# A change to a kernel

A Trainium2 kernel in Tile for eight cores. Each change is traced through the code before it is run; then its result is given, and at the end why.

## The inputs

From the reference program:

~~~python
kernel_name = 'mk_flamingo_gated_d1_seqx_r2_3cc987'
~~~

The reference program's inputs, by name, type and shape, before any split over the cores:

~~~text
x: bfloat16 [8, 512, 1024]
ctx_2048: bfloat16 [8, 512, 1024]
g_xattn: bfloat16 [1]
g_ffn: bfloat16 [1]
L0_xattn_time_decay: bfloat16 [1024]
L0_xattn_time_first: bfloat16 [1024]
L0_ffn_w1: bfloat16 [4096, 1024]
L0_ffn_b1: bfloat16 [4096]
L0_ffn_w2: bfloat16 [1024, 4096]
L0_ffn_b2: bfloat16 [1024]
~~~

## The kernel

This version passes the check below. Parts that the changes do not touch are left out, as marked.

~~~python
import math
from contextlib import ExitStack
from concourse import bass, mybir
from concourse.libnrt import PhysicalAddress, get_dma_mask_from_physical, logical_to_physical_core_id
from concourse.masks import make_identity
F = mybir.dt.float32
FR = mybir.dt.float32r
B = mybir.dt.bfloat16
H = mybir.dt.float16
ACT = mybir.ActivationFunctionType
OP = mybir.AluOpType
AX = mybir.AxisListType.X
ENG = mybir.EngineType
EIGHT = ("core_a", "core_b", "hbm")
GROUPS = [list(range(8))]
MAGIC = 1536.0
# ... lines 17 to 26 left out
def kernel(tc, ins, outs):
    nc = tc.nc
    with nc.allow_low_precision(reason="float32r, fp16 and bf16 intermediates"):
        with tc.manual_schedule(engines={ENG.PE, ENG.DVE, ENG.Activation}):
            _body(tc, nc, ins, outs[0])
def _body(tc, nc, ins, out):
# ... lines 33 to 35 left out
    with ExitStack() as st:
        P = st.enter_context(tc.sbuf_pool(name="persist", bufs=1))
        PB = st.enter_context(tc.sbuf_pool(name="pb", bufs=2))
        PS = st.enter_context(tc.psum_pool(name="ps", bufs=2))
        def bank(shape, dt, name, tag):
            return PS.tile(shape, dt, name=name, tag=tag)
        st1 = ExitStack()
        S1 = st1.enter_context(tc.sbuf_pool(name="s1", bufs=1, side="right"))
# ... lines 44 to 50 stand in the diff
        b2b = P.tile([128, 1024], B, name="b2b")
        for a in (0, 2, 1, 3):
            sy.dma_start(out=x[:, a, :], in_=x_in[a * 128 : (a + 1) * 128, :])
        sy.dma_start(out=gb[:, 0:1], in_=ins["g_xattn"][:].partition_broadcast(128))
        sy.dma_start(out=gb[:, 1:2], in_=ins["g_ffn"][:].partition_broadcast(128))
        sy.dma_start(out=pack[0:32, :], in_=ins["L0_ffn_b1"].rearrange("(a p) -> a p", p=128))
        sy.dma_start(out=pack[32:40, :], in_=ins["L0_xattn_time_decay"].rearrange("(a p) -> a p", p=128))
        sy.dma_start(out=pack[40:48, :], in_=ins["L0_xattn_time_first"].rearrange("(a p) -> a p", p=128))
        sy.dma_start(out=w1[:, 0, :], in_=w1_in[0:128, :])
        sy.dma_start(out=ctx[:], in_=c_in.rearrange("(a p) c -> p a c", p=128))
        sy.dma_start(out=w1[:, 1:4, :], in_=w1_in[128:512, :].rearrange("(a p) c -> p a c", p=128))
        own = (sy.partition_id() // 4) * 2048
        sy.dma_start(out=w2[:, 0:2048], in_=w2_in[:, bass.ds(own, 2048)])
        sy.dma_start(out=w2[:, 2048:4096], in_=w2_in[:, bass.ds(2048 - own, 2048)])
        sy.dma_start(out=b2b[:], in_=ins["L0_ffn_b2"][:].partition_broadcast(128))
        idf = P.tile([128, 128], F, name="idf")
        make_identity(nc, idf[:])
        onf = P.tile([128, 128], F, name="onf")
        g.memset(onf[:], 1.0)
        cst = P.tile([128, 4], F, name="cst")
# ... lines 71 to 78 stand in the diff
        mnb = S1.tile([128, 128], B, name="mnb")
        wrm = S1.tile([128, 512], B, name="wrm")
# ... lines 81 to 86 stand in the diff
        v.memset(wrm[:], 0.0)
        dif = S1.tile([128, 129], B, name="dif")
        g.memset(dif[:], 0.0)
        g.affine_select(out=dif[:], in_=dif[:], compare_op=OP.not_equal, fill=1.0, base=0,
                        pattern=[[-1, 129]], channel_multiplier=1)
        g.affine_select(out=dif[:], in_=dif[:], compare_op=OP.not_equal, fill=-1.0, base=1,
                        pattern=[[-1, 129]], channel_multiplier=1)
        S = S1.tile([128, 8, 513], F, name="S")
        g.memset(S[:, :, 0:1], NEG)
        gg = S1.tile([128, 4, 513], F, name="gg")
        g.memset(gg[:, :, 0:1], 0.0)
        def warm(n, tag, after=False, src=wrm):
            if after:
                v.memset(wrm[:, 0:2], 0.0)
            wp = bank([128, 512], F, "wp", tag)
            for i in range(n):
                pe.matmul(wp[:], idb[:], src[:, 0:512], start=True, stop=True, skip_group_check=True)
        th = P.tile([128, 2], F, name="th")
        ngr = S1.tile([128, 128], FR, name="ngr")
        gih = S1.tile([128, 128], H, name="gih")
        s.preload_act_table_set("sigmoid_and_others")
        prm = P.tile([128, 48], F, name="prm")
        b1c, uc = prm[:, 0:32], prm[:, 40:48]
        wc = P.tile([128, 8], F, name="wc")
        ew = P.tile([128, 8], F, name="ew")
# ... lines 112 to 117 left out
        def bn(a):
# ... lines 119 to 121 left out
            v.tensor_scalar(ve[:, a : a + 1], mv[:, a, 1:2], 0.0, 1e-5, OP.max, OP.add)
        def rstd(a, n):
            s.activation(rs[:, a : a + n], ve[:, a : a + n], ACT.Ln)
            s.activation(rs[:, a : a + n], rs[:, a : a + n], ACT.Exp, scale=-0.5)
        def nmean(eng, a, n=1):
            eng.scalar_tensor_tensor(nm[:, a : a + n], mv[:, a : a + n, 0], -1.0, rs[:, a : a + n], OP.mult, OP.mult)
        s.activation(xn[:, 2], x[:, 2], ACT.Identity, accum_out=stats[:, 2, 0, 0:1])
        s.activation(xn[:, 2], x[:, 2], ACT.Square, accum_out=stats[:, 2, 0, 1:2])
        bn(0)
        g.tensor_tensor(rs[:, 0:1], ve[:, 0:1], cst[:, 1:2], OP.pow)
        g.tensor_scalar(nm[:, 0:1], mv[:, 0, 0:1], rs[:, 0:1], -1.0, OP.mult, OP.mult)
        g.tensor_scalar(xn[:, 0], x[:, 0], rs[:, 0:1], nm[:, 0:1], OP.mult, OP.add)
# ... lines 134 to 141 left out
        v.scalar_tensor_tensor(mv[:, 2, 1:2], stats[:, 2, 0, 1:2], 1.0 / 1024, stats[:, 2, 0, 2:3], OP.mult, OP.subtract)
        v.bn_aggr(mv[:, 3, :], stats[:, 3].rearrange("p j c -> p (j c)"))
        g.tensor_scalar(nm[:, 1:2], mv[:, 1, 0:1], rs[:, 1:2], -1.0, OP.mult, OP.mult)
        g.tensor_scalar(xn[:, 1], x[:, 1], rs[:, 1:2], nm[:, 1:2], OP.mult, OP.add)
        v.tensor_scalar(ve[:, 2:4], mv[:, 2:4, 1], 0.0, 1e-5, OP.max, OP.add)
        rstd(2, 2)
        pk = bank([128, 48], B, "pk", "st")
        pe.transpose(pk[:], pack[:], idb[0:48, 0:48])
        v.tensor_copy(prm[:], pk[:])
        nmean(v, 2)
        s.activation(xn[:, 2, 0:640], x[:, 2, 0:640], ACT.Identity, bias=nm[:, 2:3], scale=rs[:, 2:3])
        v.tensor_scalar(xn[:, 3], x[:, 3], mv[:, 3, 0:1], rs[:, 3:4], OP.subtract, OP.mult)
        v.tensor_scalar(xn[:, 2, 640:1024], x[:, 2, 640:1024], mv[:, 2, 0:1], rs[:, 2:3], OP.subtract, OP.mult)
        s.activation(wc[:], prm[:, 32:40], ACT.Exp)
# ... lines 156 to 163 stand in the diff
            v.tensor_reduce(sw[:, a, 0:1], w1[:, a, :], AX, OP.max, apply_absolute_value=True)
            v.tensor_scalar(sw[:, a, 0:1], sw[:, a, 0:1], 1.0 / QMAX, 1e-8, OP.mult, OP.max)
            v.reciprocal(sw[:, a, 1:2], sw[:, a, 0:1])
            wq[a] = q = PB.tile([128, 1024], H, name="q")
# ... lines 168 to 190 stand in the diff
                s.activation(wt[:], wq.pop(a)[:], ACT.Identity, bias=cst[:, 2:3])
# ... lines 192 to 203 stand in the diff
                          start=(a == 0), stop=(a == 3 and not more), skip_group_check=True)
        nkm = S1.tile([128, 8], F, name="nkm")
        nbs = S1.tile([128, 8], F, name="nbs")
        bg = S1.tile([128, 8], F, name="bg")
        eks, kps = {}, {}
        def kmat(c):
            kps[c] = kp = bank([128, 512], F, "kp", ("k", "k", "st")[c % 3])
# ... lines 211 to 213 left out
        def km(c):
            kp = kps.pop(c)
            v.tensor_reduce(nkm[:, c : c + 1], kp[:], AX, OP.max, negate=True)
            ek = R1.tile([128, 512], F, name="ek", bufs=4)
            s.activation(ek[:], kp[:], ACT.Exp, bias=nkm[:, c : c + 1])
            s.copy(kview(c).bitcast(F), kp[:].rearrange("p (a f) -> p a f", a=4))
            eks[c] = ek
        def sscan(c):
            v.tensor_tensor_scan(S[:, c, 1:513], ew[:, c : c + 1].to_broadcast([128, 512]), eks.pop(c)[:], 0.0,
                                 OP.mult, OP.add)
        def ln(c):
            s.activation(S[:, c, 1:513], S[:, c, 1:513], ACT.Ln, scale=float(2.0**28))
        sss, dvs, xps, dps, pps, sqs, stat, es = {}, {}, {}, {}, {}, {}, {}, {}
        x1 = P.tile([128, 8, 512], FR, name="x1")
        def dpm(c):
            g.tensor_tensor(kview(c).bitcast(F), kview(c).bitcast(F),
                            S[:, c, 0:512].rearrange("p (a f) -> p a f", a=4), OP.subtract)
        def gates(c):
            dp = kview(c).bitcast(F)
            gc = gg[:, c % 4, 1:513].rearrange("p (a f) -> p a f", a=4)
            s.activation(gc, dp, ACT.Sigmoid, bias=bg[:, c : c + 1], scale=-1.0)
            sss[c] = R1.tile([128, 512], F, name="ss", bufs=4)
            s.activation(sss[c][:].rearrange("p (a f) -> p a f", a=4), dp, ACT.Sigmoid, bias=nbs[:, c : c + 1], scale=-1.0)
        def dvm(c):
            dvs[c] = dv = bank([128, 512], F, "dv", "dv")
            for a in range(4):
                n = 129 if a < 3 else 128
                pe.matmul(dv[:, a * 128 : a * 128 + n], ctx[:, a, c * 128 : (c + 1) * 128], dif[:, 0:n],
                          start=(a == 0), stop=(a == 3), skip_group_check=True)
        def xpm(c):
            xps[c] = xp = bank([128, 512], F, "xp", ("xp", "xp", "k", "k")[c % 4])
            n = 0
            for a in range(4):
                for lhs, rhs in ((x, idb), (ctx, gih)):
                    pe.matmul(xp[:, a * 128 : (a + 1) * 128], lhs[:, a, c * 128 : (c + 1) * 128], rhs[:],
                              start=(n == 0), stop=False, skip_group_check=True)
                    n += 1
        def escan(c):
            es[c] = e = R1.tile([128, 512], F, name="e", bufs=3)
            v.tensor_tensor_scan(e[:], gg[:, c % 4, 0:512], dvs.pop(c)[:], 0.0, OP.mult, OP.add)
        def ppm(c):
            pps[c] = pp = R1.tile([128, 512], FR, name="pp")
            eng = g if c in POOL_PP else v
            eng.tensor_tensor(pp[:], es.pop(c)[:], sss.pop(c)[:], OP.mult)
        def xfm(c):
            pe.matmul(xps[c][:], ngr[:], pps.pop(c)[:], start=False, stop=True, skip_group_check=True)
        def x1c(c):
            xp = xps.pop(c)
            sqs[c] = sq = R1.tile([128, 512], B, name="sq", bufs=4)
            s.copy(x1[:, c], xp[:])
            if c in (4, 5, 7):
                s.activation(sq[:], xp[:], ACT.Square)
# ... lines 266 to 269 left out
        def stats2(c):
            if c == 0:
                stat[0] = bank([128, 512], F, "sm", "st")
                stat[1] = bank([128, 512], F, "sq_ps", "st")
            pe.matmul(stat[0][:], mnr[:], x1[:, c], start=(c == 0), stop=(c == 7), skip_group_check=True)
            pe.matmul(stat[1][:], mnb[:], sqs.pop(c)[:], start=(c == 0), stop=(c == 7), skip_group_check=True)
        POOL_PP = (2, 5)
        v.tensor_scalar(gih[:], idf[:], th[:, 0:1], None, OP.mult)
        v.tensor_scalar(ngr[:], idf[:], th[:, 0:1], -1.0, OP.mult, OP.mult)
# ... lines 279 to 281 left out
        for c in range(8):
# ... lines 283 to 295 left out
            if c == 6:
                warm(3, "st", True)
        warm(3, "st", True)
        sscan(7)
        ln(7)
        v.scalar_tensor_tensor(nbs[:], uc, C28, nkm[:], OP.add, OP.add)
        v.scalar_tensor_tensor(bg[:], wc[:], C28, nkm[:], OP.add, OP.add)
        v.tensor_scalar(nbs[:], nbs[:], -1.0, None, OP.mult)
        v.tensor_scalar(bg[:], bg[:], -1.0, None, OP.mult)
        warm(8, "st", True)
        w1_scale(0)
        s.preload_act_table_set("sigmoid_and_others")
        dpm(7)
        for i in range(9):
            if i < 8:
                gates(i)
            if 3 <= i < 8:
                x1c(i - 3)
            if i < 8:
                escan(i)
            if 1 <= i < 7:
                dvm(i + 1)
                xpm(i + 1)
            if i in (4, 5):
                stats2(i - 4)
            if 1 <= i < 9:
                ppm(i - 1)
                xfm(i - 1)
            if i == 1:
                q_clamp(0)
            if i >= 6:
                stats2(i - 4)
        ZT = ("xp", "xp", "dv", "dv", "k", "st", "k", "st")
        zs = {}
        def z_a(c):
            zs[c] = zp = bank([128, 512], F, "zp", ZT[c])
            pe.matmul(zp[:], idr[:], x1[:, c], start=True, stop=False, skip_group_check=True)
        x1c(5)
        x1c(6)
        x1c(7)
        w1_scale(1)
        for c in (5, 6, 7):
            stats2(c)
# ... lines 339 to 345 stand in the diff
        nmr = S1.tile([1, 512], FR, name="nmr")
        s.activation(m2[:], stat[0][:], ACT.Square)
        s.preload_act_table_set("natural_log_exp_and_others")
# ... lines 349 to 355 stand in the diff
        def absz(c):
            if c == 3 or c >= 5:
                z_a(c)
            pe.matmul(zs[c][:], onr[0:1, :], nmr[:], start=False, stop=True, skip_group_check=True)
            azs[c] = az = R1.tile([128, 512], F, name="az", tag="ek", bufs=4)
            s.activation(az[:], zs[c][:], ACT.Abs)
        s.activation(rst[:], rst[:], ACT.Ln)
        s.activation(rst[:], rst[:], ACT.Exp, scale=-0.5)
        absz(0)
        absz(1)
        for c in range(8):
            if c >= 2:
                absz(c)
            az = azs.pop(c)
            v.tensor_tensor_reduce(az[:], az[:], rst[:], 1.0, 0.0, OP.mult, OP.max, am[:, c : c + 1])
        z0 = R1.tile([128, 512], F, name="z0", tag="e", bufs=3)
        s.copy(z0[:], zs[4][:])
        zc = {4: z0}
        for c in (7, 6, 5):
# ... lines 375 to 380 stand in the diff
            bp = bank([128, 128], F, "bp", tag)
# ... lines 382 to 388 stand in the diff
            v.tensor_reduce(sc[:, 0:1], al[:].rearrange("p r f -> p (r f)"), AX, OP.max)
            v.tensor_scalar(sc[:, 0:1], sc[:, 0:1], 1.0 / QMAX, 1e-8, OP.mult, OP.max)
            v.reciprocal(sc[:, 1:2], sc[:, 0:1])
            return sc
        def xhm(c):
            v.tensor_tensor(xh[:, c], zc.get(c, zs[c])[:], rst[:], OP.mult)
        s.preload_act_table_set("gelu_and_others")
# ... lines 396 to 408 stand in the diff
                s.activation(t, xh[:, c : c + n], ACT.Identity, bias=cst[:, 0:1], scale=sx[:, 1:2])
            else:
                eng.tensor_scalar(t, xh[:, c : c + n], sx[:, 1:2], MAGIC, OP.mult, OP.add)
            return t, c, n
        def xq_b(t, c, n):
# ... lines 414 to 467 stand in the diff
        WX = S2.tile([128, 2, 8, 8, 128], B, name="WX")
        xb = [S2.tile([128, 1024], B, name=f"xb{a}") for a in range(3)]
        def w2_part(a):
            v.tensor_reduce(sw2[:, a : a + 1], w2[:, a * 1024 : (a + 1) * 1024], AX, OP.max, apply_absolute_value=True)
        def w2_scale():
            v.tensor_reduce(sw2[:, 4:5], sw2[:, 0:4], AX, OP.max)
            v.tensor_scalar(sw2[:, 4:5], sw2[:, 4:5], 1.0 / QMAX, 1e-8, OP.mult, OP.max)
            v.reciprocal(sw2[:, 5:6], sw2[:, 4:5])
        rows = {}
        def w2_dg():
            rows[0] = dg = P.tile([128, 128], F, name="dg", tag="dg")
            v.tensor_scalar(dg[:], idf[:], sw2[:, 4:5], None, OP.mult)
        def w2_row(tag):
            rows[1] = bp = bank([128, 128], F, "bp", tag)
            pe.matmul(bp[:], onf[:], rows[0][:], start=True, stop=True)
# ... lines 483 to 492 stand in the diff
            if a < 2:
                wt, dst = q_evac(4 + a, a == 0), WD[:, a]
# ... lines 495 to 501 stand in the diff
        def xbt(n, tag):
            a, j = n // 2, n % 2
            if len(xb) == a:
                xb.append(PB.tile([128, 1024], B, name=f"xb{a}", tag="q"))
            xt[n] = tp = bank([128, 4, 128], FR, "tpx", tag)
            for c in range(4):
                pe.transpose(tp[:, c], x1[:, j * 4 + c, a * 128 : (a + 1) * 128], idr[:])
        def xbc(n, dve=False):
            a, j = n // 2, n % 2
            dst, src = xb[a][:, j * 512 : (j + 1) * 512], xt.pop(n)[:].bitcast(F).rearrange("p c f -> p (c f)")
            if dve:
# ... lines 513 to 644 stand in the diff
        EE = P.tile([128, 4, 4, 128], F, name="EE", tag="w2")
        E = [EE[:, n] for n in range(4)]
        X1 = P.tile([128, 2, 4, 8, 128], B, name="X1", tag="x1")
        pieces = [(0, 512, 512), (1, 512, 512), (2, 0, 512), (3, 0, 512)]
        pieces += [(a, c, 256) for a in (2, 3) for c in (512, 768)] + [(a, c, 256) for a in (0, 1) for c in (0, 256)]
        own_out, evs = {}, {}
        def ev_tile(pool, tag, ns):
            e = pool.tile([128, 8 * sum(pieces[n][2] for n in ns)], B, name="ev", tag=tag)
# ... lines 653 to 666 left out
        h16 = {}
        def qa(eng, a, t, k, r0=0, n=4):
            src = HT[a][:, k * 4 + r0 : k * 4 + r0 + n, t * 256 : (t + 1) * 256]
            h16[a, t, k, r0] = d = R2.tile([128, 4, 256], H, name="h16", bufs=3)[:, 0:n]
            if eng is s:
                s.activation(d, src, ACT.Identity, bias=cst[:, 0:1], scale=sh[:, 1:2])
            else:
                v.tensor_scalar(d, src, sh[:, 1:2], MAGIC, OP.mult, OP.add)
        def qb(a, t, k, r0=0, n=4):
            d = h16[a, t, k, r0]
            v.tensor_scalar(d, d, MAGIC - QMAX, MAGIC + QMAX, OP.max, OP.min)
        def qc(a, t, k, r0=0, n=4):
            v.tensor_scalar(A(a, t, k)[:, r0 : r0 + n], h16.pop((a, t, k, r0)), MAGIC, None, OP.subtract)
        KK = [(a, rr) for a in range(4) for rr in range(4)]
        def step(ps, lhs, rhs, j, a, rr, start, stop, cols=slice(0, 4)):
            it = rr * 4 + a
            pe.matmul(ps[:], lhs(a)[:, rr, j * 128 : (j + 1) * 128], rhs(it // 8)[:, cols, it % 8, :],
                      start=start, stop=stop, skip_group_check=True)
        def product(pss, lhs, rhs, start=True, stop=True, js=(0, 1), cols=slice(0, 4), inter=False):
            seq = [(j, kk) for kk in KK for j in js] if inter else [(j, kk) for j in js for kk in KK]
            for j, (a, rr) in seq:
                step(pss[j], lhs, rhs, j, a, rr, start and (a, rr) == (0, 0), stop and (a, rr) == (3, 3), cols)
        def r4(ps):
            return ps[:].rearrange("p (r f) -> p r f", f=128)
        def fin(n, ps, add=None):
            a, h0, w = pieces[n]
            nb, b0 = w // 128, h0 // 128
            fr = frow[:, b0 : b0 + nb, :]
            tmp = PB.tile([128, 4, 128], F, name="tmp", tag="wt")[:, 0:nb]
            o = own_out[n].rearrange("p (r f) -> p r f", f=128)
            xr = xb[a][:, h0 : h0 + w].rearrange("p (r f) -> p r f", f=128)
            if add is not None:
                v.tensor_tensor(tmp, r4(ps), add, OP.add)
                v.tensor_tensor(tmp, tmp, fr, OP.mult)
            else:
                v.tensor_tensor(tmp, r4(ps), fr, OP.mult)
            v.tensor_tensor(o, tmp, xr, OP.add)
        def to_root(cc, sems, ns, first):
            for arm in tc.SwitchCoreId([ENG.Pool, ENG.SP], n=256):
                me = arm.logical % 8
                top = logical_to_physical_core_id(arm.logical - me, arm.node_id_4, trn_type="TRN2")
                if me:
                    pa = PhysicalAddress.from_phys(top, node_id=arm.node_id_4)
                    mask = get_dma_mask_from_physical(int(arm) % 128, top)
                    for n, sem in zip(ns, sems):
                        cc.remote_dma(evs[n][:, me - 1, :], own_out[n], remote_sem=sem,
                                      pid=pa.pnc, routing_id=pa.rid, dma_engine_mask=mask)
                else:
                    if first:
                        cc.wait_entry_barrier(synchronizes=[evs[ns[0]]])
# ... lines 717 to 719 left out
                    for n, sem in zip(ns, sems):
                        a, h0, w = pieces[n]
                        rows = slice(a * 128, (a + 1) * 128)
                        sy.dma_start(out=out[0, rows, h0 : h0 + w], in_=own_out[n])
                        cc.wait_inc(sem, total, acquire=[evs[n]])
                        sy.dma_start(out=out[1:8, rows, h0 : h0 + w].rearrange("r p c -> p r c"), in_=evs[n])
        def pair(tag):
            return [bank([128, 512], F, "mm", tag) for j in range(2)]
        v.memset(X1[:, :, :, 0, 0:1], 0.0)
        for n in range(8):
            g.tensor_tensor(X1[:, n // 4, n % 4], WD[:, n // 4, n % 4], WD[:, n // 4, 4 + n % 4], OP.add)
# ... lines 731 to 740 left out
        frow2 = frow[:].rearrange("p r f -> p (r f)")
# ... lines 742 to 746 left out
        product(c3, lambda a: A(a, 0, 0), lambda c: WX[:, c, 4:8], stop=False, inter=True)
# ... lines 748 to 752 left out
        for j in range(2):
            s.copy(E[j], r4(c3[j]))
        c4 = pair("dv")
        product(c4, lambda a: A(a, 1, 1), lambda c: WX[:, c, 0:4], stop=False)
        for n in range(8):
            c, q = n // 4, n % 4
            g.tensor_tensor(WX[:, c, 4 + q], WX[:, c, 4 + q], X1[:, c, q], OP.add)
        for a in range(4):
            v.tensor_tensor(xb[a][:], xb[a][:], b2b[:], OP.add)
# ... lines 762 to 764 left out
            v.tensor_tensor(Y5(a), A(a, 0, 0), A(a, 0, 1), OP.add)
        for j in range(2):
            v.tensor_tensor(E[j], E[j], r4(c4[j]), OP.add)
        product(c3, Y5, lambda c: WD[:, c, 4:8], start=False)
        for a in range(4):
# ... lines 770 to 772 left out
            v.tensor_tensor(Y2(a), A(a, 1, 0), A(a, 1, 1), OP.add)
        for a in range(4):
            v.tensor_tensor(Y1(a), A(a, 0, 0), A(a, 1, 1), OP.add)
        product(c4, Y2, lambda c: WD[:, c, 0:4], start=False)
        ev_tile(P, "W1_3", (0, 1))
        for j in range(2):
            fin(j, c3[j])
            v.tensor_tensor(E[2 + j], E[j], r4(c3[j]), OP.subtract)
        with tc.collective(replica_groups=GROUPS, shared_outs=[evs[0], evs[1]], sems=3) as cc:
            passed = cc.remote_sem_update_broadcast(cc.sems[2]).ins
            to_root(cc, cc.sems[:2], range(2), False)
            cc.wait_inc(cc.sems[2], passed.remote_sem_inc(), acquire=[evs[0]])
        for n in range(4):
            g.tensor_tensor(WX[:, 0, n], WX[:, 0, n], X1[:, 0, n], OP.add)
        for a in range(4):
            v.tensor_tensor(A(a, 1, 0), A(a, 1, 0), A(a, 0, 0), OP.subtract)
        for a in range(4):
            v.tensor_tensor(A(a, 0, 1), A(a, 0, 1), A(a, 1, 1), OP.subtract)
        c1 = [bank([128, 256], F, "mm", tag) for tag in ("xp", "xp", "st", "st")]
        for n in range(4):
            product({n // 2: c1[n]}, Y1, lambda c: X1[:, c], stop=False, js=(n // 2,),
                    cols=slice(n % 2 * 2, n % 2 * 2 + 2))
        ev_tile(S2, "WD", range(2, 8))
        ev_tile(P, "W1_3", range(8, 12))
        def add1(n):
            e = E[2 + n // 2][:, n % 2 * 2 : n % 2 * 2 + 2]
            v.tensor_tensor(e, e, r4(c1[n]), OP.add)
# ... lines 800 to 802 left out
        v.tensor_tensor(E[0], E[0], r4(c4[0]), OP.subtract)
        fin(3, c4[1])
        v.tensor_tensor(E[1], E[1], r4(c4[1]), OP.subtract)
        for n in range(2):
            v.tensor_tensor(WX[:, 1, n], WX[:, 1, n], X1[:, 1, n], OP.add)
        add1(2)
        for n in range(2, 4):
            v.tensor_tensor(WX[:, 1, n], WX[:, 1, n], X1[:, 1, n], OP.add)
        add1(3)
        def scaled(n, a, c):
            v.tensor_tensor(E[n], E[n], frow[:, c : c + 4, :], OP.mult)
# ... lines 814 to 819 left out
        with tc.collective(replica_groups=GROUPS, shared_outs=[evs[n] for n in range(2, 12)], sems=10) as cc:
            to_root(cc, cc.sems[0:2], (2, 3), True)
            scaled(0, 2, 4)
            scaled(1, 3, 4)
            for n in range(4, 8):
                j, b0 = (n - 4) // 2, n % 2 * 2
                product({j: c1[n - 4]}, lambda a: A(a, 1, 0), lambda c: WX[:, c, 4:8], start=False, js=(j,),
                        cols=slice(b0, b0 + 2))
# ... lines 828 to 830 left out
                to_root(cc, cc.sems[n - 2 : n - 1], (n,), False)
            for n in range(8, 12):
                j, b0 = (n - 8) // 2, n % 2 * 2
                ps = bank([128, 256], F, "mm", "k" if n < 10 else "dv")
                product({j: ps}, lambda a: A(a, 0, 1), lambda c: WX[:, c, 0:4], js=(j,), cols=slice(b0, b0 + 2))
                half(n, b0, r4(ps), E[2 + j])
                to_root(cc, cc.sems[n - 2 : n - 1], (n,), False)
~~~

## The check

Each version is built for the chip and then run in the instruction-level simulator with its race detector on. The run must end, and the outputs must be finite and agree with the reference within bounds. A version can fail by a data race, a semaphore race, a deadlock, NaN or inf, wrong values, a read of memory that it has not written, or a refusal by the build. The simulator fills memory that was never written with NaN and refuses most reads of bytes that still belong to an earlier tile. Tile gives a tile its slot at its first write; tiles of one tag take their slots in the order in which the code first writes them, while other ready work may be reordered; a deadlock over slots is found when the kernel is built.

## Change 1, to the kernel above

~~~diff
--- before.py
+++ after.py
@@ -44,7 +44,9 @@
         R1 = st1.enter_context(tc.sbuf_pool(name="r1", bufs=2, side="right"))
         x = S1.tile([128, 4, 1024], B, name="x")
         ctx = S1.tile([128, 4, 1024], B, name="ctx")
-        w1 = P.tile([128, 4, 1024], B, name="w1", tag="W1_3")
+        w1x = P.tile([128, 6, 1024], B, name="w1", tag="W1_3")
+        w1 = w1x[:, 0:4]
+        nD = w1x[:, 4:6].rearrange("p a (b f) -> p (a b) f", f=512)
         w2 = P.tile([128, 4096], B, name="w2")
         pack = P.tile([48, 128], B, name="pack")
         gb = P.tile([128, 2], B, name="gb")
@@ -71,8 +73,10 @@
         g.memset(cst[:, 0:1], MAGIC)
         g.memset(cst[:, 1:2], -0.5)
         g.memset(cst[:, 2:3], -MAGIC)
+        g.memset(cst[:, 3:4], 2 * MAGIC)
         idb = P.tile([128, 128], B, name="idb")
         idh = P.tile([128, 128], H, name="idh")
+        idn = P.tile([128, 128], H, name="idn")
         idr = P.tile([128, 128], FR, name="idr")
         onr = S1.tile([128, 128], FR, name="onr")
         mnr = S1.tile([128, 128], FR, name="mnr")
@@ -81,6 +85,7 @@
         v.tensor_copy(idb[:], idf[:])
         v.tensor_copy(idr[:], idf[:])
         v.tensor_copy(idh[:], idf[:])
+        v.tensor_scalar(idn[:], idf[:], -1.0, None, OP.mult)
         v.tensor_copy(onr[:], onf[:])
         v.tensor_scalar(mnr[:], onf[:], 1.0 / 1024, None, OP.mult)
         v.tensor_scalar(mnb[:], onf[:], 1.0 / 1024, None, OP.mult)
@@ -156,8 +161,7 @@
         s.activation(ew[:], wc[:], ACT.Exp, scale=-1.0)
         sw = P.tile([128, 4, 2], F, name="sw")
         W1 = [P.tile([128, 8, 8, 128], B, name=f"W1_{a}") for a in range(2)]
-        T2 = P.tile([128, 9, 8, 128], B, name="W1_2")
-        W1 += [T2[:, 1:9], None]
+        W1 += [P.tile([128, 8, 8, 128], B, name="W1_2"), None]
         sw1a = P.tile([128, 4, 8, 1], F, name="sw1a")
         wq = {}
         def w1_scale(a):
@@ -168,23 +172,51 @@
             g.tensor_scalar(q[:], w1[:, a], sw[:, a, 1:2], MAGIC, OP.mult, OP.add)
         def q_clamp(a):
             v.tensor_scalar(wq[a][:], wq[a][:], MAGIC - QMAX, MAGIC + QMAX, OP.max, OP.min)
-        def w1_sum(a):
+        def w1_tr(a, tags):
             q = wq[a]
-            own, other = (q[:, 0:512], q[:, 512:1024]) if a == 2 else (q[:, 512:1024], q[:, 0:512])
-            v.scalar_tensor_tensor(other, other, MAGIC, own, OP.subtract, OP.add)
+            ps = [bank([128, 4, 128], F, "tp", tag) for tag in tags]
+            for h in range(2):
+                single = h == a % 2
+                for k in range(4):
+                    halves = (h,) if single else (0, 1)
+                    for x in halves:
+                        pe.matmul(ps[h][:, k], q[:, x * 512 + k * 128 : x * 512 + k * 128 + 128],
+                                  idh[:] if single and h == 0 else idn[:],
+                                  start=(k == 0 and x == halves[0]), stop=(k == 3 and x == halves[-1]),
+                                  skip_group_check=True)
+            wq[a] = ps
+        def w1_evac(a, act):
+            wt = PB.tile([128, 8, 128], B, name="wt")
+            for h, (ps, col, off) in enumerate(zip(wq.pop(a), (2, 3) if a % 2 == 0 else (3, 0),
+                                                   (-MAGIC, 2 * MAGIC) if a % 2 == 0 else (2 * MAGIC, MAGIC))):
+                if act:
+                    s.activation(wt[:, 4 * h : 4 * h + 4], ps[:], ACT.Identity, bias=cst[:, col : col + 1])
+                else:
+                    v.tensor_scalar(wt[:, 4 * h : 4 * h + 4], ps[:], off, None, OP.add)
+            return wt
         def q_tr(a, tag):
             tp = bank([128, 8, 128], H, "tp", tag)
             for k in range(8):
                 pe.transpose(tp[:, k], wq[a][:, k * 128 : (k + 1) * 128], idh[:])
             wq[a] = tp
-        def gather(dst, src, dst2=None, src2=None):
-            outs = [dst] + ([dst2] if dst2 is not None else [])
+        def gather(*parts):
+            outs = [dst for dst, src in parts]
             with tc.collective(replica_groups=GROUPS, shared_outs=outs, sems=1) as cc:
                 i = 0
-                if dst2 is not None:
-                    i += cc.remote_dma_broadcast_einops(dst2, src2, remote_sem=cc.sems[0], repeat="R p f -> S p R f")
-                i += cc.remote_dma_broadcast_einops(dst, src, remote_sem=cc.sems[0], repeat="R p f -> S p R f")
+                for dst, src in parts:
+                    i += cc.remote_dma_broadcast_einops(dst, src, remote_sem=cc.sems[0], repeat="R p f -> S p R f")
                 cc.wait_inc(cc.sems[0], i, acquire=outs)
+        class Gather:
+            def __init__(self, *outs):
+                self.outs, self.inc = list(outs), 0
+                self.block = tc.collective(replica_groups=GROUPS, shared_outs=self.outs, sems=1)
+                self.cc = self.block.__enter__()
+            def send(self, dst, src):
+                self.inc += self.cc.remote_dma_broadcast_einops(dst, src, remote_sem=self.cc.sems[0],
+                                                                repeat="R p f -> S p R f")
+            def done(self):
+                self.cc.wait_inc(self.cc.sems[0], self.inc, acquire=self.outs)
+                self.block.__exit__(None, None, None)
         def q_evac(a, act=False):
             wt = PB.tile([128, 8, 128], B, name="wt")
             if act:
@@ -192,12 +224,10 @@
             else:
                 v.tensor_scalar(wt[:], wq.pop(a)[:], MAGIC, None, OP.subtract)
             return wt
-        def w1_send(a, act=False):
-            wt = q_evac(a, act)
-            if a == 3:
-                W1[3] = P.tile([128, 8, 8, 128], B, name="W1_3", tag="W1_3")
-            gather(W1[a][:].rearrange("p r k f -> p r (k f)"), wt[:].rearrange("p k f -> p (k f)"),
-                   sw1a[:, a], sw[:, a, 0:1])
+        def W1flat(a):
+            return W1[a][:].rearrange("p r k f -> p r (k f)")
+        def w1_parts(a, wt):
+            return (sw1a[:, a], sw[:, a, 0:1]), (W1flat(a), wt[:].rearrange("p k f -> p (k f)"))
         def emit_k(ps, c, more):
             for a in range(4):
                 pe.matmul(ps[:, a * 128 : (a + 1) * 128], xn[:, a, c * 128 : (c + 1) * 128], idr[:],
@@ -339,7 +369,7 @@
         z_a(0)
         z_a(1)
         z_a(2)
-        q_tr(0, "dv")
+        w1_tr(0, ("dv", "k"))
         z_a(4)
         rst = S1.tile([128, 512], F, name="rst")
         m2 = R1.tile([128, 512], F, name="m2", tag="e", bufs=3)
@@ -349,7 +379,7 @@
         v.tensor_tensor(rst[:], stat[1][:], m2[:], OP.subtract)
         v.tensor_scalar(rst[:], rst[:], 0.0, 1e-5, OP.max, OP.add)
         v.tensor_scalar(nmr[:], stat[0][0:1, :], -1.0, None, OP.mult)
-        w1_send(0)
+        gather(*w1_parts(0, w1_evac(0, False)))
         am = S1.tile([128, 8], F, name="am")
         xh = S1.tile([128, 8, 512], F, name="xh", tag="S")
         azs = {}
@@ -375,6 +405,7 @@
             zc[c] = R1.tile([128, 512], F, name="zc", tag="ss", bufs=4)
             s.copy(zc[c][:], zs[c][:])
             g.tensor_tensor(xh[:, c], zc[c][:], rst[:], OP.mult)
+        g.tensor_tensor(xh[:, 4], zc[4][:], rst[:], OP.mult)
         def scale_send(cols, name, tag):
             loc = P.tile([128, 1], F, name=name + "l")
             v.tensor_reduce(loc[:], cols, AX, OP.max)
@@ -382,7 +413,7 @@
             pe.matmul(bp[:], loc[:].to_broadcast([128, 128]), idf[:], start=True, stop=True)
             v.tensor_reduce(loc[:], bp[:], AX, OP.max)
             al = P.tile([128, 8, 1], F, name=name + "a")
-            gather(al[:], loc[:])
+            gather((al[:], loc[:]))
             return al
         def scale_recv(al, name):
             sc = P.tile([128, 2], F, name=name + "s")
@@ -396,13 +427,18 @@
         al = scale_send(am[:], "gx", "k")
         q_clamp(1)
         warm(7, "k")
-        for c in range(4):
-            xhm(c)
-        q_tr(1, "xp")
+        for c in (3, 2):
+            zc[c] = R1.tile([128, 512], F, name="zc", tag="ek", bufs=4)
+            s.copy(zc[c][:], zs[c][:])
+            g.tensor_tensor(xh[:, c], zc[c][:], rst[:], OP.mult)
+        xhm(0)
+        xhm(1)
+        w1_scale(2)
+        w1_tr(1, ("xp", "st"))
         warm(4, "k")
         sx = scale_recv(al, "gx")
         xq = P.tile([128, 8, 512], B, name="xq")
-        ssc = P.tile([128, 4, 8], F, name="ssc")
+        ssc = P.tile([128, 2, 4, 8], F, name="ssc")
         def xq_a(eng, c, n):
             t = R1.tile([128, 2, 512], H, name="xq16", tag="ss", bufs=4)[:, 0:n]
             if eng is s:
@@ -414,54 +450,40 @@
             v.tensor_scalar(t, t, MAGIC - QMAX, MAGIC + QMAX, OP.max, OP.min)
         def xq_c(t, c, n):
             v.tensor_scalar(xq[:, c : c + n], t, MAGIC, None, OP.subtract)
+        def xq_d(k, t):
+            v.tensor_tensor(nD[:, k], xq[:, k + 4], xq[:, k], OP.subtract)
         a7 = xq_a(v, 7, 1)
         a6 = xq_a(s, 6, 1)
         xq_b(*a7)
         xq_c(*a7)
+        a5 = xq_a(s, 5, 1)
+        xq_b(*a6)
+        xq_c(*a6)
+        a4 = xq_a(s, 4, 1)
+        xq_b(*a5)
+        xq_c(*a5)
+        wt1 = w1_evac(1, False)
         a0 = xq_a(v, 0, 1)
-        a5 = xq_a(s, 5, 1)
-        xq_b(*a0)
-        xq_b(*a6)
-        xq_c(*a0)
-        xq_c(*a6)
         a1 = xq_a(s, 1, 1)
-        xq_b(*a5)
-        xhm(4)
-        xq_c(*a5)
-        a3 = xq_a(s, 3, 1)
-        xq_b(*a1)
-        a2 = xq_a(v, 2, 1)
-        xq_c(*a1)
-        a4 = xq_a(s, 4, 1)
-        xq_b(*a2)
-        xq_b(*a3)
-        xq_c(*a2)
-        xq_c(*a3)
         xq_b(*a4)
         xq_c(*a4)
-        w1_send(1)
+        a2 = xq_a(s, 2, 1)
+        xq_b(*a0)
+        xq_c(*a0)
+        xq_d(0, a0)
+        gather(*w1_parts(1, wt1))
+        a3 = xq_a(s, 3, 1)
+        for t in (a1, a2, a3):
+            xq_b(*t)
+            xq_c(*t)
+            xq_d(t[1], t)
         st1.close()
         S2 = st.enter_context(tc.sbuf_pool(name="s2", bufs=1, side="right"))
         R2 = st.enter_context(tc.sbuf_pool(name="r2", bufs=2, side="right"))
         HT = [S2.tile([128, 8, 512], F, name="h0")]
         hm = P.tile([128, 33], F, name="hm")
-        order = [(a, r) for a in range(4) for r in range(8)]
+        HT.append(W1[0][:].rearrange("p r k f -> p r (k f)").bitcast(F))
         TAGS = ("k", "dv", "xp", "st")
-        def mm1(group):
-            pss = [bank([128, 512], F, "mm", TAGS[idx % 4]) for idx in group]
-            for n, k in enumerate((7, 0, 6, 5, 1, 2, 3, 4)):
-                for idx, ps in zip(group, pss):
-                    a, r = order[idx]
-                    pe.matmul(ps[:], W1[a][:, r, k, :], xq[:, k, :], start=(n == 0), stop=(n == 7))
-            for idx, ps in zip(group, pss):
-                a, r = order[idx]
-                it = r * 4 + a
-                if r == 0:
-                    v.tensor_scalar(ssc[:, a], sw1a[:, a, :, 0], sx[:, 0:1], None, OP.mult)
-                    if a:
-                        HT.append(P.tile([128, 8, 512], F, name=f"h{a}", tag=f"W1_{a - 1}"))
-                s.activation(HT[a][:, r], ps[:], ACT.Gelu, bias=b1c[:, it : it + 1], scale=ssc[:, a, r : r + 1])
-                v.tensor_reduce(hm[:, idx : idx + 1], HT[a][:, r], AX, OP.max, apply_absolute_value=True)
         sw2 = P.tile([128, 6], F, name="sw2")
         frow = S2.tile([128, 8, 128], F, name="frow")
         WD = S2.tile([128, 2, 8, 8, 128], B, name="WD", tag="WD")
@@ -483,10 +505,10 @@
         def w2_row2():
             row = P.tile([128, 128], F, name="row", tag="dg")
             v.tensor_copy(row[:], rows[1][:])
-            gather(frow[:], row[:])
+            rows[2] = row
         def w2_q(a):
             wq[4 + a] = q = PB.tile([128, 1024], H, name="q")
-            g.tensor_scalar(q[:], w2[:, a * 1024 : (a + 1) * 1024], sw2[:, 5:6], MAGIC, OP.mult, OP.add)
+            s.activation(q[:], w2[:, a * 1024 : (a + 1) * 1024], ACT.Identity, bias=cst[:, 0:1], scale=sw2[:, 5:6])
         def w2_diff(c):
             v.tensor_tensor(wq[6 + c][:], wq[6 + c][:], wq[4 + c][:], OP.subtract)
         def w2_send(a):
@@ -495,7 +517,7 @@
             else:
                 wt, dst = PB.tile([128, 8, 128], B, name="wt"), WX[:, a - 2]
                 s.copy(wt[:], wq.pop(4 + a)[:])
-            gather(dst.rearrange("p r k f -> p r (k f)"), wt[:].rearrange("p k f -> p (k f)"))
+            return dst.rearrange("p r k f -> p r (k f)"), wt[:].rearrange("p k f -> p (k f)")
         def b2s():
             v.tensor_scalar(b2b[:], b2b[:], th[:, 1:2], None, OP.mult)
         xt = {}
@@ -513,132 +535,162 @@
                 v.tensor_copy(dst, src)
             else:
                 s.copy(dst, src)
-        NB11, NB00, Y1x = (R2.tile([128, 4, 256], B, name="yx", tag="h16", bufs=3) for n in range(3))
+        nY1, Y6x, Y7x = (R2.tile([128, 4, 256], B, name="yx", tag="h16", bufs=3) for n in range(3))
         WS = WD[:, 1].rearrange("p r k f -> p (r k f)")
-        Y3x, Y4x, Y6x, Y7x = (WS[:, n * 1024 : (n + 1) * 1024].rearrange("p (k f) -> p k f", k=4) for n in range(4))
-        XS = [[WS[:, 4096 + (3 * b + n) * 512 : 4608 + (3 * b + n) * 512].rearrange("p (k f) -> p k f", k=4)
-               for n in range(3)] for b in range(2)]
+        nDc = WS[:, 0:2048].rearrange("p (k f) -> p k f", k=4)
+        XS = [[WS[:, 2048 + (4 * b + n) * 512 : 2560 + (4 * b + n) * 512].rearrange("p (k f) -> p k f", k=4)
+               for n in range(4)] for b in range(2)]
+        pairs = [((0, n), (1, n)) for n in range(4, 8)] + [((1, n), (1, n + 2)) for n in range(2)]
+        pairs += [((2, n), (3, n)) for n in range(8)]
+        LAST = len(pairs) - 1
         def Bx(k, q):
             return xq[:, 4 * k : 4 * k + 4, q * 256 : (q + 1) * 256]
-        def yx(dst, a, op, b):
-            v.tensor_tensor(dst, a, b, op)
-        nss = P.tile([128, 2, 8], F, name="nss")
-        def pair_scales():
-            for a in (2, 3):
-                v.tensor_scalar(ssc[:, a], sw1a[:, a, :, 0], sx[:, 0:1], None, OP.mult)
-                v.tensor_scalar(nss[:, a - 2], sw1a[:, a, :, 0], sx[:, 0:1], -1.0, OP.mult, OP.mult)
-        side = {
-            3: lambda t: w1_scale(2),
-            4: lambda t: (q_clamp(2), w1_sum(2)),
-            5: lambda t: w1_scale(3),
-            6: lambda t: (q_tr(2, t), q_clamp(3), w1_sum(3)),
-            7: lambda t: (w1_send(2, True), w2_part(0)),
-            8: lambda t: (q_tr(3, t), w2_part(1)),
-            9: lambda t: (w1_send(3, True), w2_part(2)),
-            10: lambda t: (w2_part(3), w2_scale(), w2_q(0), w2_q(2)),
-            11: lambda t: (w2_dg(), b2s(), yx(Y3x, Bx(1, 1), OP.subtract, Bx(0, 1))),
-            12: lambda t: (q_clamp(4), q_clamp(6), w2_diff(0)),
-            13: lambda t: (q_tr(4, t), w2_row("k"), yx(Y4x, Bx(0, 0), OP.subtract, Bx(1, 0)),
-                           yx(Y1x[:], Bx(0, 0), OP.add, Bx(1, 1)),
-                           v.tensor_scalar(NB11[:], Bx(1, 1), -1.0, None, OP.mult)),
-            14: lambda t: (w2_send(0), q_tr(6, t), w2_row2(),
-                           v.tensor_scalar(NB00[:], Bx(0, 0), -1.0, None, OP.mult),
-                           yx(Y7x, Bx(1, 0), OP.add, Bx(1, 1)), yx(Y6x, Bx(0, 0), OP.add, Bx(0, 1)), pair_scales()),
-            15: lambda t: (w2_send(2), w2_q(3), w2_q(1)),
-        }
-        mm1(range(0, 4))
-        side[3](None)
-        for idx in range(4, 16):
-            mm1((idx,))
-            if idx in side:
-                side[idx](TAGS[(idx + 1) % 4])
-        HT.append(P.tile([128, 8, 512], F, name="h2", tag="W1_1"))
-        HT.append(T2[:].rearrange("p r k f -> p r (k f)").bitcast(F)[:, 0:8])
+        def scales(a):
+            v.tensor_scalar(ssc[:, 0, a], sw1a[:, a, :, 0], sx[:, 0:1], None, OP.mult)
+            v.tensor_scalar(ssc[:, 1, a], sw1a[:, a, :, 0], sx[:, 0:1], -1.0, OP.mult, OP.mult)
+        def Ax(a, r, h):
+            return W1[a][:, r, 4 * h : 4 * h + 4]
+        def A00(p):
+            (a, r), _ = pairs[p]
+            return XS[p % 2][3] if a == 1 else Ax(a, r, 0)
+        def nS0(p):
+            (a, r), _ = pairs[p]
+            return Ax(a, r, 0 if a == 1 else 1)
+        ps0 = [bank([128, 512], F, "mm", TAGS[r]) for r in range(4)]
+        for n, k in enumerate((7, 6, 5, 4, 0, 1, 2, 3)):
+            for r in range(4):
+                pe.matmul(ps0[r][:], W1[0][:, r, k, :], (nD if k < 4 else xq)[:, k, :], start=(n == 0), stop=(n == 7))
+        def gelu0(r):
+            s.activation(HT[0][:, r], ps0[r][:], ACT.Gelu, bias=b1c[:, r * 4 : r * 4 + 1], scale=ssc[:, 1, 0, r : r + 1])
         b01, b10 = {}, {}
         def half_mm(ps, lhs, rhs, start, stop):
             for k in range(4):
                 pe.matmul(ps[:], lhs[:, k, :], rhs[:, k, :], start=start and k == 0, stop=stop and k == 3,
                           skip_group_check=True)
-        def hquad(a, p, q):
-            return HT[a][:, p, q * 256 : (q + 1) * 256]
-        def hgelu(a, p, q, src, sc):
-            it = p * 4 + a
-            s.activation(hquad(a, p, q), src, ACT.Gelu, bias=b1c[:, it : it + 1], scale=sc)
-        def pair_x(p):
-            a2, a3, (x1_, x6_, x7_) = W1[2][:, p], W1[3][:, p], XS[p % 2]
-            g.tensor_tensor(x1_, a2[:, 0:4], a3[:, 4:8], OP.add)
-            g.tensor_tensor(x6_, a3[:, 0:4], x1_, OP.subtract)
-            g.tensor_tensor(x7_, a2[:, 4:8], x1_, OP.subtract)
+        def hquad(t, q):
+            return HT[t[0]][:, t[1], q * 256 : (q + 1) * 256]
+        def hgelu(t, q, src, neg):
+            a, r = t
+            it = r * 4 + a
+            s.activation(hquad(t, q), src, ACT.Gelu, bias=b1c[:, it : it + 1], scale=ssc[:, neg, a, r : r + 1])
+        def pair_x(p, eng=g):
+            (a, r), (b, q) = pairs[p]
+            x1_, x6_, x7_, a00 = XS[p % 2]
+            if a == 1:
+                v.tensor_tensor(a00, Ax(a, r, 1), Ax(a, r, 0), OP.subtract)
+            eng.tensor_tensor(x1_, Ax(b, q, 1), A00(p), OP.subtract)
+            eng.tensor_tensor(x6_, x1_, Ax(b, q, 0), OP.subtract)
+            eng.tensor_tensor(x7_, x1_, nS0(p), OP.subtract)
         def pair_a(p):
+            t0, t1 = pairs[p]
             b01[p] = bank([128, 256], F, "mm", "k")
             b10[p] = bank([128, 256], F, "mm", "dv")
             b11 = bank([128, 256], F, "mm", "xp")
-            half_mm(b01[p], W1[2][:, p, 0:4], Y3x, True, False)
-            half_mm(b10[p], W1[3][:, p, 4:8], Y4x, True, False)
-            half_mm(b11, XS[p % 2][0], Y1x, True, True)
-            e = hquad(2, p, 0)
+            half_mm(b01[p], A00(p), nDc[:, :, 256:512], True, False)
+            half_mm(b10[p], Ax(*t1, 1), nDc[:, :, 0:256], True, False)
+            half_mm(b11, XS[p % 2][0], nY1, True, True)
+            e = hquad(t0, 0)
             s.copy(e, b01[p][:])
             v.tensor_tensor(e, e, b10[p][:], OP.add)
             v.tensor_tensor(e, b11[:], e, OP.subtract)
         def pair_b(p):
-            half_mm(b01[p], W1[2][:, p, 4:8], NB11, False, False)
-            half_mm(b10[p], W1[3][:, p, 0:4], NB00, False, False)
-            hgelu(2, p, 1, b01[p][:], nss[:, 0, p : p + 1])
-            hgelu(3, p, 0, b10[p][:], nss[:, 1, p : p + 1])
+            t0, t1 = pairs[p]
+            half_mm(b01[p], nS0(p), Bx(1, 1), False, False)
+            half_mm(b10[p], Ax(*t1, 0), Bx(0, 0), False, False)
+            hgelu(t0, 1, b01[p][:], 1)
+            hgelu(t1, 0, b10[p][:], 1)
         def pair_c(p):
+            t0, t1 = pairs[p]
             half_mm(b10[p], XS[p % 2][1], Y6x, False, True)
             half_mm(b01[p], XS[p % 2][2], Y7x, False, True)
-            e = hquad(2, p, 0)
-            v.tensor_tensor(hquad(3, p, 1), e, b10.pop(p)[:], OP.add)
+            e = hquad(t0, 0)
+            v.tensor_tensor(hquad(t1, 1), e, b10.pop(p)[:], OP.add)
             v.tensor_tensor(e, e, b01.pop(p)[:], OP.add)
         def pair_gelu(p):
-            hgelu(3, p, 1, hquad(3, p, 1), ssc[:, 3, p : p + 1])
-            hgelu(2, p, 0, hquad(2, p, 0), ssc[:, 2, p : p + 1])
+            t0, t1 = pairs[p]
+            hgelu(t1, 1, hquad(t1, 1), 0)
+            hgelu(t0, 0, hquad(t0, 0), 0)
         def hmax(col, src):
             v.tensor_reduce(hm[:, col : col + 1], src, AX, OP.max, apply_absolute_value=True)
         def pair_max(p):
-            hmax(17 + 2 * p, HT[3][:, p])
-            hmax(16 + 2 * p, HT[2][:, p])
+            (a, r), (b, q) = pairs[p]
+            hmax(5 + 2 * p, HT[b][:, q])
+            hmax(4 + 2 * p, HT[a][:, r])
+        G = {}
+        def w1_first():
+            W1[3] = P.tile([128, 8, 8, 128], B, name="W1_3", tag="W1_3")
+            G[0] = Gather(sw1a[:, 2], W1flat(2), sw1a[:, 3], W1flat(3))
+        def w1_more(a):
+            for part in w1_parts(a, w1_evac(a, True)):
+                G[0].send(*part)
+        def w2_first():
+            G[1] = Gather(frow[:], *(x[:, n].rearrange("p r k f -> p r (k f)") for x, n in ((WD, 0), (WX, 0), (WX, 1))))
         pside = {
-            0: lambda: (q_clamp(7), q_clamp(5)),
-            1: lambda: w2_diff(1),
-            2: lambda: q_tr(7, "st"),
-            3: lambda: w2_send(3),
+            0: lambda: (w1_tr(2, ("st", "st")), q_clamp(3), w1_first(), w1_more(2)),
+            1: lambda: (w1_tr(3, ("st", "st")), w1_more(3), w2_part(0)),
+            2: lambda: w2_part(1),
+            3: lambda: w2_part(2),
+            4: lambda: (w2_part(3), G[0].done(), scales(2), scales(3), w2_scale(), w2_dg()),
+            5: lambda: (w2_row("st"), w2_q(0), w2_q(2), q_clamp(4)),
+            6: lambda: (w2_row2(), q_clamp(6), w2_diff(0), q_tr(4, "st"), w2_first(), G[1].send(*w2_send(0))),
+            7: lambda: (q_tr(6, "st"), G[1].send(frow[:], rows[2][:]), G[1].send(*w2_send(2))),
+            8: lambda: (w2_q(3), b2s()),
+            9: lambda: (w2_q(1), q_clamp(7)),
+            10: lambda: (q_clamp(5), w2_diff(1), q_tr(7, "st")),
+            11: lambda: G[1].send(*w2_send(3)),
+            LAST: lambda: G[1].done(),
         }
-        pair_x(0)
+        scales(0)
+        s.copy(nDc, nD)
+        v.scalar_tensor_tensor(nY1[:], Bx(0, 0), -1.0, Bx(1, 1), OP.mult, OP.subtract)
+        w1_scale(3)
+        v.tensor_tensor(Y6x[:], Bx(0, 0), Bx(0, 1), OP.add)
+        v.tensor_tensor(Y7x[:], Bx(1, 0), Bx(1, 1), OP.add)
+        scales(1)
+        q_clamp(2)
+        pair_x(0, v)
         pair_x(1)
+        gelu0(0)
+        gelu0(1)
         pair_a(0)
+        gelu0(2)
+        gelu0(3)
         pair_b(0)
-        for p in range(8):
-            if p + 1 < 8:
+        for n in range(4):
+            hmax(n, HT[0][:, n])
+        for p in range(LAST + 1):
+            if p < LAST:
+                if p == 5:
+                    HT.append(P.tile([128, 8, 512], F, name="h2", tag="W1_1"))
+                    HT.append(W1[2][:].rearrange("p r k f -> p r (k f)").bitcast(F))
                 pair_a(p + 1)
             else:
-                hmax(30, hquad(2, 7, 1))
+                hmax(30, hquad(pairs[p][0], 1))
                 for n in range(4):
                     xbt(n, TAGS[(1 + n) % 4])
             if p:
                 pair_gelu(p - 1)
             pair_c(p)
-            if p + 2 < 8:
+            if p + 2 <= LAST:
                 pair_x(p + 2)
-            if p + 1 < 8:
+            if p < LAST:
                 pair_b(p + 1)
             if p:
                 pair_max(p - 1)
             if p in pside:
                 pside[p]()
-        pair_gelu(7)
+        pair_gelu(LAST)
         for n in range(4):
             xbc(n)
         hmax(31, HT[3][:, 7])
-        hmax(32, hquad(2, 7, 0))
+        hmax(32, HT[2][:, 7, 0:256])
         warm(3, "st", src=b2b)
         al2 = scale_send(hm[:], "gh", "k")
         for n in range(4, 8):
             xbt(n, TAGS[(1 + n) % 4])
             xbc(n, n == 7)
         q_tr(5, "st")
-        w2_send(1)
+        gather(w2_send(1))
         warm(4, "st", src=b2b)
         sh = scale_recv(al2, "gh")
         V = [HT[a][:].bitcast(B).rearrange("p r (t f) -> p r t f", t=2) for a in range(4)]
~~~

### Trace

1. Hunks, in order.
 - `w1x` [128,6,1024] B under tag "W1_3"; `w1` becomes its planes 0:4 and `nD` its planes 4:6 seen as [128,4,512].
 - `cst[:, 3:4]` = 2·MAGIC, and a new fp16 `idn` = −I.
 - `T2` (9 rows) becomes a plain tile "W1_2" (8 rows).
 - `w1_sum` goes; `w1_tr` (matmuls into two fp32 banks) and `w1_evac` come. `gather` takes parts; class `Gather` keeps a collective open between `send` and `done`. `w1_send` goes.
 - `w1_tr(0, ("dv", "k"))`; the first gather is rewritten; `xh[:, 4]` moves to Pool; `zc` for c=3,2 uses tag "ek"; `w1_scale(2)` moves earlier; `w1_tr(1, ("xp", "st"))`.
 - xq order changes, `xq_d` fills `nD`; `ssc` gets a sign plane; HT[1] aliases W1[0]; `mm1` goes.
 - `w2_q` moves to ACT; `w2_row2` keeps its row in `rows[2]` and `w2_send` returns its destination and source instead of gathering.
 - The pair section has 14 pairs, a new `pside` table and open collectives G[0], G[1]; HT[2] takes tag "W1_1", HT[3] aliases W1[2].

2. `w1_tr` values. For a=0, h=0 is single with `idh`: the bank holds q0 + 1536, and `w1_evac` adds −MAGIC (col 2). For h=1, two passes of `idn` give −(q0+q1) − 3072, offset 2·MAGIC (col 3). For a=1, h=0 is the double with col 3; h=1 is single with `idn`, −q1 − 1536, offset MAGIC (col 0). Results lie within ±254, exact in bf16. `idn` and `cst` are written in the preamble. Closed for values.

3. `w1_tr` flags: `start=(k == 0 and x == halves[0])`. Does the second half at k=1 accumulate on stale data? The Trainium skill's PSUM page says the first matmul clears the bits of the whole bank, and later ones overwrite where the bit is clear and add where it is set. k=1, x=0 overwrites, x=1 adds. One [128,4,128] F tile is 2048 bytes, exactly a bank. Closed.

4. Slots around `w1_tr(0)`. Tag "dv": z2, tp, z3. Tag "k": tp, z4, z6. z3 and z6 each need a bank that `w1_evac(0, False)` frees; it precedes `absz(0)` in the code. For `w1_tr(1, ("xp", "st"))`, xp comes free through `xhm(0)` and `xhm(1)`, and st through the copies of z5 and z7, all earlier. No cycle.

5. xq16 tiles, tag "ss", 4 slots. Order of first writes: 7,6,5,4,0,1,2,3. When a2 is first written the live ones are at most a4,a0,a1,a2; a3 waits for `xq_c(*a4)`, which precedes it on DVE and needs only ACT's earlier a4. `xq_d(0, a0)` reads xq[:,4] and xq[:,0], both written by then. Closed.

6. ps0: Σ A0·(x1−x0) − (A0+A1)·x1 = −(A0·x0 + A1·x1), with the negative `ssc[:, 1, 0]` from `scales(0)`. k=0..3 read `nD`, written by all four `xq_d` calls. Correct.

7. "q" slots (2): w1_scale(2) takes the one freed by `w1_tr(0)`, w1_scale(3) the one freed by `w1_tr(1)`. wq4 and wq6 at pside 5 follow `w1_tr(2)` and `w1_tr(3)`; wq7 at 8 follows `q_tr(4)` and `w2_diff(0)`; wq5 at 9 follows `q_tr(6)`. Closed.

8. Aliased HT[1] = W1[0]. Pair 0 = ((0,4),(1,4)). `hgelu(t1, 0, ...)` writes row 4, floats 0:256, the bytes of Ax(0,4,0); its readers are `pair_x(0)` and the b01 matmul in `pair_a(0)`. `pair_c(0)` overwrites Ax(0,4,1) after `pair_b(0)` has used `nS0`. Pairs 4 and 5 write rows 0..3, read only by ps0. All readers precede in the code and share one tile, so Tile orders them. The same pattern holds for HT[3] on W1[2]. HT[2], tag "W1_1", is appended at p=5, after `pair_b(5)` at p=4, the last reader of W1[1].

9. Pair banks: b01 "k" and b10 "dv" have two live generations; `pair_a(p+1)` needs the bank freed by `pair_c(p-1)`. ps0[0] and ps0[1] are freed by `gelu0(0)`, `gelu0(1)`, ps0[2] by `gelu0(2)` before b11 of pair 1. "st" is taken singly or in pairs, with the evacuation before the next request. Closed. hm columns 0..3, 4..29 and 30,31,32 are all covered.

10. WS: `nDc` takes elements 0:2048, XS 2048:6144, inside 8192. G[1] writes only WD[:,0], WX and frow; WD[:,1] is filled by `gather(w2_send(1))` after the loop. Closed.

11. W1[3] slot: `w1_first` at pside 0 takes "W1_3" after the last readers of `w1x`, namely `w1_scale(3)`, the ps0 matmuls and `s.copy(nDc, nD)`, all earlier. No slot cycle.

12. Who orders the arrival of W1[2] and W1[3] before their first read? G[0] opens at p=0, sends part 2 at p=0 and part 3 at p=1. The only wait is `G[0].done()` in pside[4]. pairs has 4 + 2 entries before ((2,0),(3,0)), so that pair is index 6. In the loop `if p + 2 <= LAST: pair_x(p + 2)` stands above `if p in pside: pside[p]()`. By hand:
 - p=0: pair_x(2), then open and send.
 - p=3: pair_x(5), pair ((1,1),(1,3)), W1[1] only.
 - p=4: pair_a(5), pair_gelu(3), pair_c(4), pair_x(6), pair_b(5), pair_max(3), then pside[4] with `done`.
 So pair_x(6) is issued before the wait.

13. What does pair_x(6) touch? `eng.tensor_tensor(x1_, Ax(b, q, 1), A00(p), OP.subtract)` with b=3, q=0 and A00(6) = Ax(2,0,0): Pool reads W1[3][:,0,4:8] and W1[2][:,0,0:4]. The next lines read W1[3][:,0,0:4] and W1[2][:,0,4:8]. Row 0 is filled by remote writes from another core. Could an earlier line acquire it? `send` only adds to `self.inc`; the acquire stands in `done` alone. The Trainium skill's DMA page says the data is known landed only when the full completion count has arrived. A dependency on the local send would say nothing about a peer's write. pair_a(6), at p=5, is after `done`, so only pair_x(6) is uncovered.

14. Could Pool reordering hide it? The acquire follows the read in the code, so Tile sees the read as earlier and can only hold the wait behind it. The remote writes and the read stay unordered on every schedule.

15. G[1] for comparison: WD, WX and frow are read after `G[1].done()` at LAST=13, the writes to XS being in WD[:,1]. No second case found. `w2_part` 0..3 at p=1..4 precede `w2_scale`.

16. Weighing. The fault is the read of W1[2]/W1[3] row 0 in pair_x(6) one place ahead of `G[0].done()`. Sends are issued about three pairs earlier, so bytes may well have landed in simulated time, and what remains is unordered access between remote writes and a Pool read, which the race detector reports. If they had not landed, it would be a read of unwritten bytes; that is the second possibility. The forecast is a data race.

Verdict before the run: it fails with a data race (chance of passing: 6 in 100).

### Result

The version failed with a data race.

~~~text
concourse.bass_interp.WorkerRaceCondition: Worker process crashed during simulation: 1 (exit code 1), 2 (exit code 1), 3 (exit code 1), 4 (exit code 1), 5 (exit code 1), 6 (exit code 1), 7 (exit code 1), 8 (exit code 1)
Worker 1 raised bass_rust.RaceCondition: Multi-core race on W1_3_951: prior op issued by core 0, current op issued by core 0 (detected on core 0)
READ(W1_3_951) without proper synchronization with prior op WRITE(W1_3_951) that updates collective_3_88 to 12, but this READ only waited on collective_3_88 >= 0.
Prior Instruction I-1022 :  PL RemoteDMABroadcastHostgenTriggerAnt wait:S[Activation_88]>=104 out=[dt.bfloat16@W1_3_951_set:[[8192, 128], [1, 8192]]] in=[dt.bfloat16@wt_1018_set:[[1024, 128], [1, 1024]]] contiguous_bytes=2048 remote_sem=104 remote_sem_name=collective_3_88 local_sem_update=SyncUpdate(sync_type='semaphore', id=111, ant_name='DMAHOSTGEN0_88', update_mode='sem-add-imm', update_value=16, update_reg=None) src_stride_d=0 src_stride_i=262144 src_stride_j=0 dst_stride_s=2048 dst_stride_i=262144 dst_stride_j=0 dim_i=128 dim_j=1 dst_shared=False cce=0 cce_dtype=0 replica_group_size=8 por [cut]
Current Instruction I-1148 :  PL TensorTensor wait:S[DMAHOSTGEN0_88]>=64 out=[dt.bfloat16@WD_795_set+10240:[[16384, 128], [1, 512]]] in=[dt.bfloat16@W1_3_951_set+512:[[8192, 128], [1, 512]], dt.bfloat16@W1_2_228_set:[[8192, 128], [1, 512]]] op=AluOpType.subtract  update:S[Pool_88]++1 layer=timed_kernel
Prior Instruction Traceback:
File "kernel.py", line 31, in kernel
_body(tc, nc, ins, outs[0])
File "kernel.py", line 681, in _body
pside[p]()
File "kernel.py", line 630, in <lambda>
1: lambda: (w1_tr(3, ("st", "st")), w1_more(3), w2_part(0)),
File "kernel.py", line 625, in w1_more
G[0].send(*part)
File "kernel.py", line 215, in send
self.inc += self.cc.remote_dma_broadcast_einops(ds
~~~

## Trying a fix

Steps 12 and 13 found it. I-1148 is the first subtraction of `pair_x(6)`: `W1_3_951_set+512` is `Ax(3, 0, 1)`, and `WD_795_set+10240` is `XS[0][0]`. Its `DMAHOSTGEN0_88>=64` covers local sends only; `collective_3_88` is unwaited. `G[0].done()` must precede p=4.

~~~diff
--- before.py
+++ after.py
@@ -630,6 +630,6 @@
             1: lambda: (w1_tr(3, ("st", "st")), w1_more(3), w2_part(0)),
             2: lambda: w2_part(1),
-            3: lambda: w2_part(2),
-            4: lambda: (w2_part(3), G[0].done(), scales(2), scales(3), w2_scale(), w2_dg()),
+            3: lambda: (w2_part(2), G[0].done()),
+            4: lambda: (w2_part(3), scales(2), scales(3), w2_scale(), w2_dg()),
             5: lambda: (w2_row("st"), w2_q(0), w2_q(2), q_clamp(4)),
             6: lambda: (w2_row2(), q_clamp(6), w2_diff(0), q_tr(4, "st"), w2_first(), G[1].send(*w2_send(0))),
~~~

Both sends stand at p=0 and p=1, so `done` at p=3 announces the full count before `pair_x(6)` at p=4, and every later reader of `W1[2]`, `W1[3]` and `sw1a` waits for it. No tile or space total changes. Pool may now wait at that read, but all four sends precede it and need nothing from it. The remaining risk is a second fault hidden behind this race, in G[1], the aliased tiles or the value bounds. Chance of passing: 80 in 100.

The patched version was refused by the build.

~~~text
[INTERNAL_ERROR] [NCC_INLA001] Unhandled exception with message: === BIR verification failed ===
Reason: Instruction output is consumed by FP32r matmult I-237 but is not rounded to FP32r
Instruction: I-254
Opcode: TensorCopy
Instruction Source: (TensorCopy: I-254)Source Kernel "test_kernel:timed_kernel"File "kernel.py",line 249
~~~

### A second try, on top of the first

The race is no longer reported; the build's verifier now refuses another point, which the first try did not touch. Line 249 of the failing version, counted from the hunk headers, is `s.copy(kview(c).bitcast(F), ...)` in `km`, the TensorCopy I-254. It writes plain F. The reader I-237 is an FP32r matmult, likely one of `emit_k` on `xn`, since `kview`, whose definition is left out, likely returns the used columns of `xn` and so shares its storage. Why the verifier passed this before the change is not shown by the message. The repair tried here keeps K unrounded and outside FR storage. `W1[2]` is a bf16 tile of 16 KiB per partition that nothing uses before G[0] opens, and since the change has exactly eight rows. Redefining `kview` on it moves `km`, `dpm` and `gates` together.

~~~diff
--- before.py
+++ after.py
@@ -242,4 +242,6 @@
         def kview(c):
             return xn[:, :, c * 128 : (c + 1) * 128]
+        def kview(c):
+            return W1[2][:, c].rearrange("p (a h) f -> p a (h f)", a=4)
         def km(c):
             kp = kps.pop(c)
~~~

Row c of `W1[2]` holds 1024 bf16, which is 4 by 128 floats after the bitcast, so all three printed users keep their shape and values. Their last reads in `gates` precede G[0], whose shared outputs include the tile. No space total grows. The risks are a left-out use that needs `kview` inside `xn`, a verifier whose objection has another source, and a further fault not yet shown. Chance of passing: 62 in 100.

The patched version passed the check.

The pass confirms the two patches together: the race and the refusal are gone. `done` now acquires before `pair_x(6)`, with no extra barrier, and K stays unrounded in `W1[2]`; no part of the change is given up. That `kview` lay in the columns of `xn` is shown by the context lines of the second diff. That I-237 is a matmul of `emit_k`, that `xn` is FR storage and that no left-out line uses `kview` rest on lines not printed. The first try's "must precede p=4" is stricter than the rule: `done` need only stand above `pair_x(6)` in the code. "The race is no longer reported" showed nothing until this pass, because the refused version gave no simulator result. The patched version was not run on a chip.

## Why change 1 failed

The deciding rule, settled for eight cores, is that `wait_inc` declares a count and, of the accesses to its acquire buffers, only later ones wait. Before the change, `w1_send` called `gather`, which declared its wait at once, so every reader of W1[2] and W1[3] came later in code order. The open `Gather` took that away.

The refusal has its own rule, given by the message: the verifier wants an instruction output that an FP32r matmult consumes to be rounded to FP32r. With `kview` on `W1[2]`, the plain F copy no longer goes where it went before, and the build accepts it. In the printed code only `dpm` and `gates` read K, and no matmul does, so the second patch keeps the same values in other bytes: it satisfies the verifier and plays no part in curing the race, which the first patch removes. The runs do not show why the kernel before the change passed with the same `s.copy` line.

On a chip the unordered read would be harmful too: on cores 1 to 7 row 0 is core 0's push, and nothing in the code holds the read until it lands. The Trainium skill's DMA page calls data landed only at the full count. The harm was not run.

The trace in hindsight. Steps 12 and 13 decided the race.

Step 13 is false in "Row 0 is filled by remote writes from another core": sender R fills row R, so on core 0 row 0 is its own push, and the reported prior op was issued by core 0.

Step 14 is false in "can only hold the wait behind it": `wait_inc` executes nothing here, so there is no wait to hold; of the accesses to its acquire buffers, only later ones wait.

The result settles step 16's choice between unordered access and unwritten bytes. The build's later refusal concerns the `s.copy` in `km`, which no step of the trace looked at; the patched version passed once `kview` was moved.

To carry over. When a collective is kept open across a software-pipelined loop, find the earliest read or write that needs the arrived data or reuses its buffers, here the prefetch `pair_x(p + 2)`, and check that the acquiring `wait_inc` stands above it in code order.
